# A change to a kernel

A Trainium2 kernel in Tile. Each change is traced through the code before it is run; then its result is given, and at the end why.

## The inputs

From the reference program:

~~~python
kernel_name = 'mk_adj_preln_d2_adj_1024_c7a37e'
def setup_inputs(seed: int = 0):
    np.random.seed(seed)
    _w = jnp.asarray
    def _rec_inputs():
        import jax
        import jax.numpy as jnp
        _gk = jax.random.key(seed)
        x = 7.22e-05 + 1 * jax.random.normal(jax.random.fold_in(_gk, 1), (2708, 1024), jnp.float32)
        _w = (1.0 + jnp.arange(2708, dtype=jnp.float32)) ** -0.5
        _w = _w / _w.mean()
        _pij = jnp.clip(0.0118168 * _w[:, None] * _w[None, :], 0.0, 1.0)
        _a = jax.random.uniform(jax.random.fold_in(_gk, 2), (2708, 2708)) < _pij
        adj = _a.astype(jnp.int32)
        return x, adj
    x, adj = _rec_inputs()
    def _L0_gnn_setup():
        import jax, jax.numpy as jnp
        import numpy as np
        N, D, O = (8192, 1024, 1024)
        key = jax.random.key(seed)
        ks = jax.random.split(key, 6)
        s = 1.0 / np.sqrt(D)
        x = jax.random.normal(ks[0], (N, D), dtype=jnp.float32)
        adj = jax.random.randint(ks[1], (N, N), 0, 2, dtype=jnp.int32)
        Wf = jax.random.normal(ks[2], (D, D), dtype=jnp.float32) * s
        Wg = jax.random.normal(ks[3], (D, D), dtype=jnp.float32) * s
        W = jax.random.normal(ks[4], (D, O), dtype=jnp.float32) * s
        bf = jnp.zeros((D,), dtype=jnp.float32)
        bg = jnp.zeros((D,), dtype=jnp.float32)
        bW = jnp.zeros((O,), dtype=jnp.float32)
        return {'x': x, 'adj': adj, 'Wf': Wf, 'bf': bf, 'Wg': Wg, 'bg': bg, 'W': W, 'bW': bW}
    _L0_gnn_all = _L0_gnn_setup()
    _L0_gnn_in = {k: v for k, v in _L0_gnn_all.items() if k in ('Wf', 'bf', 'Wg', 'bg', 'W', 'bW', )}
    del _L0_gnn_all
    def _L1_gnn_setup():
        import jax, jax.numpy as jnp
        import numpy as np
        N = 8192
        F_IN = 1024
        F_OUT = 1024
        ALPHA = 0.2
        NEG_INF = -9000000000000000.0
        key = jax.random.key(seed)
        k0, k1, k2, k3, k4 = jax.random.split(key, 5)
        input = jax.random.normal(k0, (N, F_IN), dtype=jnp.float32)
        W = jax.random.normal(k1, (F_IN, F_OUT), dtype=jnp.float32) * np.sqrt(2.0 / (F_IN + F_OUT)).astype(np.float32)
        a1 = jax.random.normal(k2, (F_OUT, 1), dtype=jnp.float32) * 0.05
        a2 = jax.random.normal(k3, (F_OUT, 1), dtype=jnp.float32) * 0.05
        adj = jax.random.randint(k4, (N, N), 0, 2, dtype=jnp.int32)
        return {'input': input, 'adj': adj, 'W': W, 'a1': a1, 'a2': a2}
    _L1_gnn_all = _L1_gnn_setup()
    _L1_gnn_in = {k: v for k, v in _L1_gnn_all.items() if k in ('W', 'a1', 'a2', )}
    del _L1_gnn_all
    return {
        "x": x,
        "adj": adj,
        "L0_gnn_Wf": _L0_gnn_in["Wf"],
        "L0_gnn_bf": _L0_gnn_in["bf"],
        "L0_gnn_Wg": _L0_gnn_in["Wg"],
        "L0_gnn_bg": _L0_gnn_in["bg"],
        "L0_gnn_W": _L0_gnn_in["W"],
        "L0_gnn_bW": _L0_gnn_in["bW"],
        "L1_gnn_W": _L1_gnn_in["W"],
        "L1_gnn_a1": _L1_gnn_in["a1"],
        "L1_gnn_a2": _L1_gnn_in["a2"],
    }
~~~

## The kernel

This version passes the check below. Parts that the changes do not touch are left out, as marked.

~~~python
from contextlib import ExitStack
import concourse.bass as bass
import concourse.tile as tile
from concourse import mybir
from concourse.masks import make_identity
from concourse._compat import with_exitstack
FP = mybir.dt.float32
BF = mybir.dt.bfloat16
I32 = mybir.dt.int32
AF = mybir.ActivationFunctionType
OP = mybir.AluOpType
AX = mybir.AxisListType
BIG = 2.0 ** 100
EPS = 1e-5
ALPHA = 0.2
P = 128
W = 512
B32 = 32
M1, M5, M6, M7, M3, M2, M4 = range(7)
BY_SCORES = (M1, M6, M5, M2, M7, M3, M4)
class InOrder:
    class Engine:
        def __init__(self, owner, engine):
            self.owner, self.engine = owner, engine
        def __getattr__(self, name):
            f = getattr(self.engine, name)
            def issue(*a, **k):
                i = f(*a, **k)
                return self.owner.tc.keep_in_program_order(i) if self.owner.hold else i
            return issue
    def __init__(self, tc):
        self.tc, self.nc, self.hold = tc, tc.nc, False
        self.vector = self.Engine(self, tc.nc.vector)
    def __getattr__(self, name):
        return getattr(self.nc, name)
# ... lines 36 to 51 left out
):
    nc = InOrder(tc)
    N, D = x.shape
    NC = D // P
    NH = NC // 2
    NP = N // W
    NM = P // 2
    NY = N - NP * W - P
    assert NP == 5 and 0 < NY <= B32 and NY % 2 == 0
    width = [W + NM, W + NM, W + NY, W, W]
    base = [sum(width[:p]) for p in range(NP)]
    F = W // P
    MONO, TINY = F * NP, F * NP + 1
    NT = TINY + 1
# ... lines 66 to 68 left out
    places = [[(slice(0, P), start_of_tile(t))] for t in range(MONO)]
    places.append([(slice(0, NM), base[0] + W), (slice(NM, P), base[1] + W)])
    places.append([(slice(B32 * g, B32 * g + NY), base[2] + W) for g in range(P // B32)])
    pieces = [[(t, P) for t in full(p)] + ([(MONO, NM), (MONO, NM), (TINY, NY)][p:p + 1] if p < 3 else [])
              for p in range(NP)]
    first_col = [sum(len(q) for q in pieces[:p]) for p in range(NP)]
    NCOL = sum(len(q) for q in pieces)
    HALF = first_col[1] + F
    col_of = {t: first_col[p] + i for p in reversed(range(NP)) for i, (t, _) in enumerate(pieces[p])}
    pairs = [(t, t + 1) for t in range(0, MONO, 2)]
    NQ = len(pairs)
    pair_of = {t: (t // 2, t % 2) for t in range(MONO)}
    LEFT = NQ
    units = pairs + [(MONO, TINY)]
    order_of_units = [(q, k) for k in range(2) for q in range(NQ)] + [(LEFT, 0), (LEFT, 1)]
    WX, HX = width[0], width[0] // 2
    consts = ctx.enter_context(tc.tile_pool(name="consts", bufs=1))
    slots = ctx.enter_context(tc.tile_pool(name="slots", bufs=54))
    strm = ctx.enter_context(tc.tile_pool(name="strm", bufs=12))
    gts = ctx.enter_context(tc.tile_pool(name="gts", bufs=1))
    stats = ctx.enter_context(tc.tile_pool(name="stats", bufs=4))
    psum = ctx.enter_context(tc.tile_pool(name="psum", bufs=8, space=bass.MemoryType.PSUM))
    dram = ctx.enter_context(tc.tile_pool(name="dram", bufs=1, space=bass.MemoryType.DRAM))
    def slot(name, shape=(P, WX), dt=FP):
        return slots.tile(list(shape), dt, tag="slot", name=name)
    def stream(name, shape=(P, D), dt=FP):
        return strm.tile(list(shape), dt, tag="strm", name=name)
    def in_16(o, i):
        n = o.shape[0]
        k = n // 16 * 16
        return [(o, i)] if n in (k, 1) or not k or i.shape[0] != n else [(o[:k], i[:k]), (o[k:], i[k:])]
    def load(o, i):
        for a, b in in_16(o, i):
            tc.keep_in_program_order(nc.sync.dma_start(a, b))
    def store(o, i):
        for a, b in in_16(o, i):
            nc.gpsimd.dma_start(a, b)
    def bank(name, shape=(P, W), dt=FP):
        return psum.tile(list(shape), dt, tag="bank", name=name)
    def both(name):
        return [gts.tile([P, NH * WX], FP, tag=f"gt{e}", name=f"{name}{e}") for e in range(2)]
    hs_d = [dram.tile([P, 8, NH, P], FP, name=f"hs_d{q}") for q in range(NQ)]
    groups = [[q, q + 1] for q in range(0, NQ, 2)]
    group_of = {q: (i, j) for i, g in enumerate(groups) for j, q in enumerate(g)}
    assert sorted(group_of) == list(range(NQ))
    hg_d = [[dram.tile([P, 7, len(g), W], FP, name=f"hg{l}_d{i}") for i, g in enumerate(groups)] for l in range(2)]
    hsl_d = dram.tile([P, 2, NH, P], FP, name="hsl_d")
    hgl_d = [dram.tile([P, 2, W + P], FP, name=f"hgl{l}_d") for l in range(2)]
    md_d = dram.tile([P, 7, NH, W], FP, name="md_d")
    wt_d = [dram.tile([P, 4, NH, W], FP, name=f"wt{l}_d") for l in range(2)]
    mk_d = [dram.tile([P, NQ + 1, 2, width[p]], BF, name=f"mk_d{p}") for p in range(NP)]
    x1_d = [dram.tile([P if t < TINY else NY, D], FP, name=f"x1_d{t}") for t in range(NT)]
    ident = consts.tile([P, P], FP, name="ident")
    make_identity(nc, ident)
    identb = consts.tile([P, P], BF, name="identb")
    nc.vector.tensor_copy(identb, ident)
    eps = consts.tile([P, 1], FP, name="eps")
    nc.vector.memset(eps, EPS)
    ones = consts.tile([P, P], FP, name="ones")
    nc.vector.memset(ones, 1.0)
    tinyT = consts.tile([P, 2, NH, B32], FP, name="tinyT")
    picks = []
    for name, gs in (("pick_lo", (0, 1)), ("pick_hi", (0, 2, 3))):
        t = consts.tile([P, P], FP, name=name)
        cols = lambda g: ident[:, B32 * g:B32 * (g + 1)]
        nc.gpsimd.tensor_tensor(t[:, :B32], cols(gs[0]), cols(gs[1]), OP.add)
        for g in gs[2:]:
            nc.gpsimd.tensor_tensor(t[:, :B32], t[:, :B32], cols(g), OP.add)
        for g in range(1, P // B32):
            nc.gpsimd.tensor_copy(t[:, B32 * g:B32 * (g + 1)], t[:, :B32])
        picks.append(t)
    carry = consts.tile([P, 2, NH, P], FP, name="carry")
    flip = [0]
    def copy(o, i):
        flip[0] ^= 1
        (nc.vector.tensor_copy if flip[0] else nc.scalar.copy)(o, i)
    later, credit = [], [0.0]
    def put(us, go, fetch=None, takes_psum=False, ready=None):
        later.append([us, fetch, go, takes_psum, ready])
    def one():
        for it in later[:2]:
            if it[1]:
                it[1]()
                it[1] = None
        us, _, go = later.pop(0)[:3]
        go()
        return us
    def behind(us, psum_free=False):
        credit[0] = min(credit[0] + us, 2 * us)
        while later and credit[0] > 0 and (psum_free or not later[0][3]) and (not later[0][4] or later[0][4]()):
            credit[0] -= one()
    def flush():
        while later:
            one()
    wab = [consts.tile([P, D], FP, name=f"wab{k}") for k in range(2)]
    def row_to_all(v, t):
        load(t, bass.AP(tensor=v.tensor, offset=v.offset, ap=[[0, P], [1, D]]))
        return t
    junk = consts.tile([P, W], BF, name="junk")
    def dot(o, a, b, more=0.0):
        n = o.shape[0]
        part = stats.tile([P, 2], FP, name="part")
        for e in range(2):
            nc.vector.scalar_tensor_tensor(junk[:n], a[e], 1.0, b[e], op0=OP.mult, op1=OP.mult, accum_out=part[:n, e:e + 1])
        nc.vector.scalar_tensor_tensor(o, part[:n, 0:1], more, part[:n, 1:2], op0=OP.add, op1=OP.add)
    def halves(t):
        return [t[:, e * W:(e + 1) * W] for e in range(2)]
    def row_halves(name, from_stream=False):
        return halves(stream(name)) if from_stream else [slot(name)[:, :W] for _ in range(2)]
    def spread(o, cols):
        at = 0
        for g in range(0, len(cols), 4):
            ps = bank("sp_ps")
            w = 0
            for cl in cols[g:g + 4]:
                n = cl.shape[0]
                nc.tensor.transpose(ps[:, w:w + n], cl.to_broadcast([n, P]), ident[:n, :n])
                w += n
            copy(o[:, at:at + w], ps[:, :w])
            at += w
    def add(o, a, b):
        nc.vector.tensor_tensor(o, a, b, OP.add)
    def sub(o, a, b):
        nc.vector.tensor_tensor(o, a, b, OP.subtract)
    def columns_of(p, col):
        return [col[:n, i:i + 1] for i, (_, n) in enumerate(pieces[p])]
    def load_rows_of(t, o, a):
        for e in range(2):
            if t == TINY:
                nc.gpsimd.memset(o[e], 0.0)
            for ps, r in places[t]:
                load(o[e][ps], a[r:r + ps.stop - ps.start, e * W:(e + 1) * W])
    def by_quarters(a, r, e):
        return [(slice(B32 * g, B32 * g + NY), a[r:r + NY, e * W + g * P:e * W + (g + 1) * P]) for g in range(P // B32)]
    of_rows = {}
    def moments(t):
        n = t[0].shape[0]
        st = stats.tile([P, 2, 6], FP, name="bn")
        for e in range(2):
            nc.vector.bn_stats(st[:n, e], t[e])
        mv = stats.tile([P, 2], FP, name="mv")
        nc.vector.bn_aggr(mv[:n], st[:n].rearrange("p a b -> p (a b)"))
        rs = stats.tile([P, 2], FP, name="rs")
        nc.scalar.activation(rs[:n, :1], mv[:n, 1:2], AF.Sqrt, bias=eps[:n])
        of_rows[id(t)] = mv, rs
    def normalize(t, into=None):
        n = t[0].shape[0]
        if id(t) not in of_rows:
            moments(t)
        mv, rs = of_rows.pop(id(t))
        nc.vector.reciprocal(rs[:n, :1], rs[:n, :1])
        nc.vector.tensor_scalar(rs[:n, 1:], mv[:n, :1], rs[:n, :1], -1.0, op0=OP.mult, op1=OP.mult)
        for e in range(2):
            nc.scalar.activation((into or t)[e], t[e], AF.Relu, bias=rs[:n, 1:], scale=rs[:n, :1])
    def left_h(l, hm, ht):
        for e in range(2):
            store(hgl_d[l][:, e, :W], hm[e])
            for d in range(NH):
                g = slice(B32 * d, B32 * (d + 1))
                store(hgl_d[l][g, e, W:], ht[e][g, d * P:(d + 1) * P])
    def pair_h(l, q, ha, hb):
        n = P
        on = nc.vector if l else nc.gpsimd
        g1, g2 = stream("g1", (P, 2, W)), stream("g2", (P, 2, W))
        s1, s2, s3, s4 = g1[:n, 0], g1[:n, 1], g2[:n, 0], g2[:n, 1]
        on.tensor_tensor(s1, ha[1], hb[1], OP.add)
        on.tensor_tensor(s2, s1, ha[0], OP.subtract)
        on.tensor_tensor(s3, ha[0], ha[1], OP.subtract)
        on.tensor_tensor(s4, hb[0], s2, OP.subtract)
        i, j = group_of[q]
        for m, h in ((M1, ha[0]), (M2, hb[0]), (M4, hb[1])):
            store(hg_d[l][i][:n, m, j], h)
        store(hg_d[l][i][:n, M5:M6 + 1, j], g1[:n])
        store(hg_d[l][i][:n, M7:M3 + 1, j], g2[:n])
    u = consts.tile([P, NC], FP, name="u")
    v = consts.tile([P, NC], FP, name="v")
    c0 = consts.tile([P, 1], FP, name="c0")
    r_ = consts.tile([P, NCOL], FP, name="r")
    vb = [None, None]
    made, turned_tiles = set(), set()
    def make_pairs():
        xs, hT = {}, {}
        def fetch(q):
            xs[q] = []
            for t in units[q]:
                xs[q].append(row_halves("x"))
                load_rows_of(t, xs[q][-1], x)
        def norms(q):
            for k in range(2):
                normalize(xs[q][k])
        def rows(q):
            left_h(0, *xs[q]) if q == LEFT else pair_h(0, q, *xs[q])
        def turned(q, k, e):
            t = units[q][k]
            ps = bank("h_ps", (P, NH, P))
            for c in range(NH):
                nc.tensor.transpose(ps[:, c, :], xs[q][k][e][:, c * P:(c + 1) * P], ident)
            for i, (s, n) in enumerate(pieces[0]):
                if s == t:
                    o = first_h[e].rearrange("p (c i) -> p c i", c=NH)[:, :, i * P:i * P + n]
                    nc.vector.tensor_copy(o, ps[:, :, :n])
            return ps
        def transposes(q):
            if q == LEFT:
                two = stream("hsl", (P, 2, NH, P))
                for e in range(2):
                    nc.scalar.copy(two[:, e], turned(q, 0, e))
                    nc.scalar.copy(tinyT[:, e], turned(q, 1, e)[:, :, :B32])
                store(hsl_d.rearrange("p e c j -> p (e c j)"), two.rearrange("p e c j -> p (e c j)"))
            else:
                ts = [stream("hsT", (P, 2, NH, P)) for _ in range(4)]
                hT[q] = ts, lambda i: ts[i // 2][:, i % 2]
                for k, e, i in ((0, 0, 0), (0, 1, 3), (1, 0, 7), (1, 1, 6)):
                    nc.scalar.copy(hT[q][1](i), turned(q, k, e))
            turned_tiles.update(units[q])
        def sums(q):
            if q == LEFT:
                return
            ts, i = hT.pop(q)
            at = {m: i(k) for k, m in enumerate(BY_SCORES)}
            add(at[M5], i(7), at[M4])
            sub(at[M6], at[M5], at[M1])
            sub(at[M7], at[M1], i(7))
            sub(at[M3], at[M2], at[M6])
            for g, t in enumerate(ts):
                store(hs_d[q][:, 2 * g:2 * g + 2].rearrange("p m c j -> p (m c j)"), t.rearrange("p m c j -> p (m c j)"))
        def dots(q):
            for k, t in enumerate(units[q]):
                c = col_of[t]
                dot(r_[:, c:c + 1], xs[q][k], [vb[e][:, :W] for e in range(2)], c0)
                if t == MONO:
                    nc.gpsimd.dma_start(r_[:NM, HALF:HALF + 1], r_[NM:, c:c + 1])
        def drop(q, what):
            seen.setdefault(q, set()).add(what)
            if len(seen[q]) == 2:
                xs.pop(q)
        def last(q):
            sums(q)
            drop(q, "sums")
            made.add(q)
        def bias(q):
            dots(q)
            drop(q, "dots")
        seen = {}
        put_norms = lambda q: put(4.2, lambda: norms(q), lambda: fetch(q))
        put_rows = lambda q: put(0.5, lambda: rows(q))
        put_dots = lambda q: put(3.2, lambda: bias(q), ready=lambda: vb[0] is not None)
        todo = [0, 1, LEFT] + list(range(2, NQ))
        put_norms(todo[0])
        for i, q in enumerate(todo):
            if i + 1 < len(todo):
                put_norms(todo[i + 1])
            put_rows(q)
            put(0.5, lambda q=q: transposes(q), takes_psum=True)
            if i > 1:
                put_dots(q)
            put(2.7 if q != LEFT else 0.0, lambda q=q: last(q))
            if i == 1:
                put_dots(todo[0])
                put_dots(todo[1])
    def make_until(q):
        while min(q, NQ - 1) not in made:
            one()
    def load_rows(w, c, name):
        t = stream(name)
        load(t, w[c * P:(c + 1) * P, :])
        return t
    wgT, wfT, M, m_left = [None, None], {}, {}, {}
    def fetch_wg(b):
        return [load_rows(wg, 4 * b + i, "wg") for i in range(4)]
    def transposed_wg(b, ws):
        wgT[b] = [slot(f"wgT{c}_{b}")[:, :W] for c in range(NC)]
        turn = lambda ps, c, i: nc.tensor.transpose(ps[:, i * P:(i + 1) * P], ws[i][:, c * P:(c + 1) * P], ident)
        if b == 0:
            ps = [bank("wT_ps") for _ in range(NC)]
# ... lines 344 to 354 left out
    def bias_of_g(i, ws):
        dot(u[:, i:i + 1], halves(ws[i % 4]), halves(bfb))
    def transposed_wf(a):
        wt = rows_of_wf.pop(a)
        wfT[a] = [slot(f"wfT{a}_{e}", (P, NH, P)) for e in range(2)]
        for e in range(2):
            ps = bank("wT_ps", (P, NH, P))
            for c in range(NH):
                nc.tensor.transpose(ps[:, c, :], wt[:, e * W + c * P:e * W + (c + 1) * P], ident)
            nc.scalar.copy(wfT[a][e], ps)
        dot(v[:, a:a + 1], halves(wt), halves(bgb))
    def side_of_q(m, k, s):
        m_left[m, k] = s
        store(md_d[:, m, k, :], s)
    def half_row_of_M(a, b):
        ps = bank("M_ps")
        for c in range(NC):
            nc.tensor.matmul(ps, wfT[a][c // NH][:, c % NH, :], wgT[b][c], start=(c == 0), stop=(c == NC - 1))
        M[a, b] = slot(f"M{a}_{b}")[:, :W]
        nc.scalar.copy(M[a, b], ps)
        if b == 0:
            side_of_q(M1 if a < NH else M2, a % NH, M[a, b])
    def left_of_q(k):
        a11, a12, a21, a22 = M.pop((k, 0)), M.pop((k + NH, 0)), M.pop((k, 1)), M.pop((k + NH, 1))
        s1, s2, s4 = (slot(f"ms{i}")[:, :W] for i in range(3))
        add(s1, a21, a22)
        side_of_q(M5, k, s1)
        sub(s2, s1, a11)
        side_of_q(M6, k, s2)
        sub(s4, a12, s2)
        side_of_q(M3, k, s4)
        sub(a21, a11, a21)
        side_of_q(M7, k, a21)
        side_of_q(M4, k, a22)
# ... lines 389 to 394 left out
    later[0][1]()
    later[0][1] = None
    bfb = row_to_all(bf, wab[0])
    transposed_wg(0, ws)
# ... lines 399 to 407 left out
            for g in range(2):
                spread(vb[g][:, :W], [v[:, 4 * g + j:4 * g + j + 1] for j in range(4)])
            ws = fetch_wg(1)
        bias_of_g(a, ws)
        if a == NH + 2:
            transposed_wg(1, ws)
        behind(2.0 if a < NH else 5.0, True)
    for k in range(NH):
        for a in (k, k + NH):
            half_row_of_M(a, 1)
            wfT.pop(a)
            behind(5.5, True)
        left_of_q(k)
    while not turned_tiles.issuperset(t for t, _ in pieces[0]):
        one()
    def accumulate(left, right, K, h, order, then, evict, name, prepare={}, rate=0.0, by_k=False, more={}):
        acc = {}
        at = {M1: "x", M2: "x", M5: "y", M3: "y", M6: "z", M7: "z", M4: "v" if by_k else "z"}
        for m in order:
            start = at[m] not in acc
            if start:
                acc[at[m]] = [bank(f"{name}{at[m]}{d}") for d in range(NH)]
            ps = [t[:, :h] for t in acc[at[m]]]
            for k, d in ([(k, d) for k in range(K) for d in range(NH)] if by_k else
                         [(k, d) for d in range(NH) for k in range(K)]):
                nc.tensor.matmul(ps[d], left(m, k, d), right(m, k), start=(start and k == 0),
                                 stop=(k == K - 1 and m not in more), skip_group_check=True)
                if by_k and d == NH - 1 and k % 3 == 2:
                    behind(rate)
                if by_k and d == NH - 1 and k == K // 2 and (m, k) in more:
                    more[m, k]()
                if not by_k and k == K - 1:
                    evict[m](d, ps[d])
                    behind(rate)
            if by_k:
                if m in more:
                    more[m](ps)
                for d in range(NH):
                    evict[m](d, ps[d])
                behind(rate)
            if m in prepare:
                prepare[m]()
            if m in then:
                then[m]()
    def in_pairs(name):
        return [slot(f"{name}_{g}", (P, 2, HX)) for g in range(2)]
    def project_q(p, then={}):
        w = width[p]
        h = w // 2
        R = first_h if p == 0 else both("hT")
        lo, hi = (t.rearrange("p (c i) -> p c i", c=NH) for t in R)
        o = 0
        for t, n in pieces[p]:
            if p == 0:
                break
            for e, side in enumerate((lo, hi)):
                s = side[:, :, o:o + n]
                if t == TINY:
                    nc.scalar.copy(s, tinyT[:, e, :, :NY])
                elif t == MONO:
                    load(s, hsl_d[:, e, :, NM:])
                else:
# ... lines 470 to 476 left out
        def second():
            for g in range(2):
                sub(lo[:, 2 * g:2 * g + 2, :h], hi[:, 2 * g:2 * g + 2, h:w], T1[g][:, :, :h])
        def fourth():
            sub(hi[:, :, :h], hi[:, :, :h], lo[:, :, :h])
        B = [in_pairs(f"B{m}") for m in range(7)]
        m1, m15, u2 = in_pairs("m1"), in_pairs("m15"), in_pairs("u2")
        part = lambda t, d: t[d // 2][:, d % 2, :h]
        L = {}
        def left(m, k, d):
            if m not in L:
                L.clear()
                if p == 0:
                    L[m] = [m_left.pop((m, k)) for k in range(NH)]
                else:
                    two = [stream(f"md{m}", (P, 2, W)) for _ in range(2)]
                    for g in range(2):
                        load(two[g], md_d[:, m, 2 * g:2 * g + 2, :])
                    L[m] = [two[k // 2][:, k % 2] for k in range(NH)]
            return L[m][k][:, d * P:(d + 1) * P]
        def right(m, k):
            return {M1: lo[:, k, :h], M2: hi[:, k, :h], M3: hi[:, k, h:w], M5: T1[k // 2][:, k % 2, :h],
                    M6: lo[:, k, :h], M7: lo[:, k, h:w], M4: hi[:, k, :h]}[m]
        def plus(o, a, bias, b):
            nc.vector.scalar_tensor_tensor(o, a, bias, b, op0=OP.add, op1=OP.add)
        def sides(m):
            for g in range(2):
                i = lambda t: t[g][:, :, :h]
                if m == M3:
                    sub(i(B[M5]), i(u2), i(B[M1]))
                elif m == M7:
                    sub(i(B[M6]), i(B[M3]), i(B[M5]))
                    sub(i(B[M7]), i(B[M3]), i(u2))
                else:
                    sub(i(B[M4]), i(B[M2]), i(B[M6]))
# ... lines 512 to 529 left out
        def fetch(q):
            a = stream("adj_i", (P, k4, 2, P), I32)
            b = slot("adj_t", (P, 2, P), I32) if tail else None
            raw[q] = a, b
            body = adj[r0:r0 + k4 * P].rearrange("(i p) j -> p i j", p=P)
            last = adj[r0 + k4 * P:r0 + w]
            if q < LEFT:
                j0 = start_of_tile(pairs[q][0])
                load(a.rearrange("p i k j -> p i (k j)"), body[:, :, j0:j0 + 2 * P])
                if tail:
                    load(b[:tail].rearrange("p k j -> p (k j)"), last[:, j0:j0 + 2 * P])
                return
            for k, at, j, n in ((0, 0, base[0] + W, NM), (0, NM, base[1] + W, NM), (1, 0, base[2] + W, NY)):
                load(a[:, :, k, at:at + n], body[:, :, j:j + n])
                if tail:
                    load(b[:tail, k, at:at + n], last[:, j:j + n])
        def negate(o, i):
            nc.vector.tensor_scalar(o, i, 0.0, -BIG, op0=OP.is_le, op1=OP.mult)
# ... lines 548 to 579 left out
    def first_masks(p, step):
        fetch, convert, turn = makers[p]
        if step == 0:
            fetch(0)
            fetch(1)
        elif step == 1:
            convert(0)
        else:
            turn(0)
    def load_mask(p, q, k):
        mt = slot("maskl", (P, WX), BF)
        w = width[p]
        load(mt[:, :w], mk_d[p][:, q, k, :])
        return mt
    def column_max(p, acc, between=None):
        m = stats.tile([P, 5], FP, name="mcol")
# ... lines 596 to 608 left out
    def inverse_sums(p, acc):
        w = width[p]
        r = slot("rr")
        for o in range(0, w, w // 2):
            ps = bank("sum_ps")[:, :w // 2]
            nc.tensor.matmul(ps, ones, acc[:, o:o + w // 2], start=True, stop=True)
            nc.vector.reciprocal(r[:, o:o + w // 2], ps)
        return r
    exps, LAG = [0], 2
    def exps_until(n):
        while exps[0] < n:
            one()
    def total(p, sm, s, n, start):
        w = width[p]
        if start:
            nc.vector.tensor_copy(sm[:, :w], s[:, :w])
        else:
            add(sm[:n, :w], sm[:n, :w], s[:n, :w])
    def aggregate(l, p, S, sm, then={}, rate=3.0):
# ... lines 628 to 637 left out
        def second():
            exps_until(2 * NQ + 2 + LAG)
            for q in range(NQ):
                sub(wa_(q)[:, hi], wb_(q)[:, hi], wa_(q)[:, hi])
            for q in range(NQ):
                sub(wa_(q)[:, lo], wb_(q)[:, hi], t1(q))
        def fourth():
            for q in range(NQ):
                sub(wb_(q)[:, lo], wb_(q)[:, lo], wa_(q)[:, lo])
        hc = {}
        def left(m, q, d):
            i, j = group_of[q]
            if (m, i) not in hc:
                hc[m, i] = stream("hc", (P, 2, W))
                load(hc[m, i], hg_d[l][i][:, m])
            return hc[m, i][:, j, d * P:(d + 1) * P]
        def left_over(ps, e, s, start=False):
            two = stream("hl", (P, W + P))
            load(two, hgl_d[l][:, e])
            for d in range(NH):
                nc.tensor.matmul(ps[d], two[:, d * P:(d + 1) * P], S[MONO][:, s], start=start, stop=False,
                                 skip_group_check=True)
            for d in range(NH):
                g = slice(B32 * d, B32 * d + NY)
                nc.tensor.matmul(ps[d], two[g, W:], S[TINY][g, s], start=False, stop=True, skip_group_check=True)
        def into_m15():
            ps = [bank(f"gw{d}")[:, :h] for d in range(NH)]
            left_over(ps, 1, hi, True)
            for d in range(NH):
                add(get("m15", d), ps[d], get("m15", d))
        def right(m, q):
            if m == M5:
                return t1(q)
            s = wa_(q) if m in (M1, M6, M7) else wb_(q)
            return s[:, hi if m in (M3, M7) else lo]
        G = [None, None]
        tmp = {}
        part = lambda t, d: t[d // 2][:, d % 2, :h]
        def g(e, d, s):
            if G[0] is None:
                G[:] = both("gT")
            return G[e].rearrange("p (c i) -> p c i", c=NH)[:, d, s]
        def get(name, d):
            if name not in tmp:
                tmp[name] = in_pairs(name)
            return part(tmp[name], d)
# ... lines 684 to 691 left out
        of = lambda e, s: G[e].rearrange("p (c i) -> p c i", c=NH)[:, :, s]
        by = lambda s, k: inverse[0][:, s].rearrange("p (o i) -> p o i", o=1).to_broadcast([P, NH, k])
        def scale():
            for e, s, k in ((0, slice(0, w), w), (1, hi, h)):
                nc.gpsimd.tensor_tensor(of(e, s), of(e, s), by(s, k), OP.mult)
# ... lines 697 to 703 left out
    def right_of_W(l, k, los, his):
        b11, b12, b21, b22 = los[:, :W], los[:, W:], his[:, :W], his[:, W:]
        t1 = slot("wT1")[:, :W]
        sub(t1, b12, b11)
        sub(b12, b22, b12)
        sub(b22, b22, t1)
        sub(b21, b21, b22)
        for i, s in enumerate((t1, b22, b12, b21)):
            store(wt_d[l][:, i, k, :], s)
    def load_W(l, m):
        ts = [stream("w", (P, 2, W)) for _ in range(2)]
        for g, t in enumerate(ts):
            if m in (M1, M2, M3):
                r, c = (2 * g * P, 0) if m == M1 else ((2 * g + NH) * P, 0 if m == M2 else W)
                load(t, w_in[l][r:r + 2 * P, c:c + W].rearrange("(k p) o -> p k o", p=P))
            else:
                load(t, wt_d[l][:, {M5: 0, M6: 1, M7: 2, M4: 3}[m], 2 * g:2 * g + 2, :])
        return [ts[k // 2][:, k % 2] for k in range(NH)]
    def project(l, p, G, finish, then={}, by_pair=False, rate=2.0):
        col = lambda i: [t[:, :, i * P:(i + 1) * P] for t in G]
        todo = [(full(p)[i], full(p)[i + 1], col(i), col(i + 1)) for i in range(0, F, 2)]
# ... lines 725 to 734 left out
        lefts = []
# ... lines 736 to 764 left out
        copy1 = nc.vector.tensor_copy if by_pair and l == 0 else nc.scalar.copy
        for group, left in (zip([[t] for t in todo], [[t] for t in lefts]) if by_pair else [(todo, lefts)]):
            acc, tmp = {}, {}
            for m in (M1, M2, M5, M6, M3, M7, M4):
                start = m in (M1, M5, M6)
                w_ = ws.pop(m) if m in ws else load_W(l, m)
                which = "x" if m in (M1, M2) else "y" if m in (M5, M3) else "z"
                for i, (ta, tb, _, _) in enumerate(group):
# ... lines 773 to 782 left out
                    if m == M1:
                        copy1(t(M1), ps)
                    elif m == M2:
                        finish(ta, 0, ps)
                    elif o is None:
                        add(t(m), ps, t(M1))
                    elif join is None:
                        add(t(o), ps, t(o))
                        finish(tb if m != M3 else ta, 0 if m == M4 else 1, t(o))
                    else:
                        finish(tb if m != M3 else ta, 0 if m == M4 else 1, ps)
                    if join and m == M6:
                        join(tb, 1, t(M5))
                        join(ta, 1, t(M6))
                        join(tb, 0, t(M1))
                    behind(rate)
                if other and m in (M1, M2, M5, M3):
                    for_other(m, w_)
                if m in then:
                    then.pop(m)()
    wa = consts.tile([P, 2, NC], FP, name="wa")
    f = [consts.tile([P, n], FP, name=f"f{k}") for k, n in enumerate((NCOL, NT))]
    f2s = consts.tile([P, NT], FP, name="f2s")
    for k in range(2):
        nc.vector.memset(f[k], 0.0)
    def prepare_W():
        ab, rows = [], {}
        def fetch(l, k):
            if l == 1 and not ab:
                for k2, a in enumerate((a1, a2)):
                    row_to_all(a, wab[k2])
                ab.extend(halves(t) for t in wab)
            rows[l, k] = [load_rows(w_in[l], c, "w_rows") for c in (k, k + NH)]
        def go(l, k):
            two = rows.pop((l, k))
            if l == 1:
                for i, c in enumerate((k, k + NH)):
                    for j in range(2):
                        dot(wa[:, j, c:c + 1], halves(two[i]), ab[j])
            right_of_W(l, k, *two)
        for l in range(2):
            for k in range(NH):
                put(2.7 if l == 0 else 8.0, lambda l=l, k=k: go(l, k), lambda l=l, k=k: fetch(l, k))
    def spread_wa():
        for k in range(2):
            spread(wab[k], [wa[:, k, c:c + 1] for c in range(NC)])
    known = set()
    mx = [None] * NP
    def once(q, k):
        return NY if units[q][k] == TINY else P
    def raise_max(p, q, k, mk):
        w, n = width[p], once(q, k)
        if mx[p] is None:
            mx[p] = slot(f"mx{p}")
            nc.gpsimd.memset(mx[p], -2 * BIG)
        t = units[q][k]
        nc.vector.scalar_tensor_tensor(mx[p][:n, :w], mk[:n], f[1][:n, t:t + 1], mx[p][:n, :w], op0=OP.add, op1=OP.max)
    def put_max(p, q):
        for k in range(2):
            mk = []
            put(0.7, lambda k=k, mk=mk: raise_max(p, q, k, mk[0][:, :width[p]]),
                lambda k=k, mk=mk: mk.append(load_mask(p, q, k)))
    def scores(p, B):
        w = width[p]
        h = w // 2
        lo, hi = slice(0, h), slice(h, w)
        fetch, convert, turn = makers[p]
        rb = slot("rb")
        spread(rb, columns_of(p, r_[:, first_col[p]:]))
        acc = slot("acc")
        S = [None] * NT
        rate = (0.6, 1.0, 0.65, 0.65, 0.65)[p]
        lefts = {}
        def product(q, m, ps, start):
            n, i = P, BY_SCORES.index(m)
            if i % 2 == 0:
                t = stream("As", (P, 2, NH, P))
                lefts[q] = t
                k = min(2, 7 - i)
                load(t[:, :k].rearrange("p m c j -> p (m c j)"),
                     hs_d[q][:, i:i + k].rearrange("p m c j -> p (m c j)"))
            for c in range(NH):
                nc.tensor.matmul(ps[:n, :h], lefts[q][:, i % 2, c, :n], B[m][c // 2][:, c % 2, :h],
                                 start=(start and c == 0), stop=(c == NH - 1), skip_group_check=True)
        def finish(q, s, k):
            n, mk = once(q, k), mk_sb[p, q]
            nc.vector.scalar_tensor_tensor(s[:, :w], s[:, :w], 0.0, mk[:, k, :w], op0=OP.max, op1=OP.add)
            if q == 0 and k == 0:
                nc.vector.tensor_copy(acc[:, :w], s[:, :w])
            else:
                nc.vector.tensor_tensor(acc[:n, :w], acc[:n, :w], s[:n, :w], OP.max)
            if q in known:
                raise_max(p, q, k, mk[:n, k, :w])
        def last(q, sb, Z, m1):
            n = P
            product(q, M4, Z, False)
            add(sb[:n, lo], Z[:n, :h], m1[:n, lo])
            finish(q, sb, 1)
            mk_sb.pop((p, q))
            behind(rate, True)
        nc.hold = True
        left_over = None
        for q in range(NQ):
            n = P
            make_until(q + 2)
            if q + 2 <= LEFT:
                fetch(q + 2)
            sa, sb = slot("Sa"), slot("Sb")
            S[pairs[q][0]], S[pairs[q][1]] = sa, sb
            X, Y, Z = (bank(f"s{k}") for k in "xyz")
            m1, t = slot("sm1"), slot("st")
            product(q, M1, X, True)
            for s in (lo, hi):
                add(m1[:n, s], X[:n, :h], rb[:n, s])
            if left_over:
                left_over()
            product(q, M6, Z, True)
            add(t[:n, lo], Z[:n, :h], m1[:n, hi])
            behind(rate, True)
            product(q, M5, Y, True)
            add(t[:n, hi], Y[:n, :h], m1[:n, hi])
            if q + 1 <= LEFT:
                convert(q + 1)
            behind(rate, True)
            product(q, M2, X, False)
            add(sa[:n, lo], X[:n, :h], rb[:n, lo])
            behind(rate, True)
            product(q, M7, Z, False)
            add(sb[:n, hi], Z[:n, :h], t[:n, hi])
            behind(rate, True)
            product(q, M3, Y, False)
            add(sa[:n, hi], Y[:n, :h], t[:n, lo])
            finish(q, sa, 0)
            if q + 1 <= LEFT:
                turn(q + 1)
            behind(2 * rate, True)
            left_over = lambda q=q, sb=sb, Z=Z, m1=m1: last(q, sb, Z, m1)
        sm, st = slot("Sa"), slot("Sb")
        S[MONO], S[TINY] = sm, st
        X, Y, Z = (bank(f"s{k}") for k in "xyz")
# ... lines 923 to 925 left out
        def part(ps, e, m, start):
            for c in range(NH):
                nc.tensor.matmul(ps[:, :h], t[:, e, c], B[m][c // 2][:, c % 2, :h], start=(start and c == 0),
                                 stop=(c == NH - 1), skip_group_check=True)
# ... lines 930 to 932 left out
        for c in range(NH):
            for g, (e, m) in enumerate(((0, M1), (1, M2), (0, M5), (1, M3))):
                nc.tensor.matmul(Z[B32 * g:B32 * (g + 1), :h], tinyT[:, e, c], B[m][c // 2][:, c % 2, :h], start=(c == 0),
                                 stop=(c == NH - 1), skip_group_check=True)
        nc.scalar.copy(zs[:, :h], Z[:, :h])
        part(X, 1, M2, False)
        add(sm[:, lo], X[:, :h], rb[:, lo])
        behind(rate, True)
        part(Y, 0, M5, True)
        part(Y, 1, M3, False)
        add(sm[:, hi], Y[:, :h], m1[:, hi])
        finish(LEFT, sm, 0)
        for s, pick in zip((lo, hi), picks):
            V = bank("sv")
            nc.tensor.matmul(V[:, :h], pick, zs[:, :h], start=True, stop=True)
            add(st[:, s], V[:, :h], rb[:, s])
        finish(LEFT, st, 1)
        mk_sb.pop((p, LEFT))
        behind(rate, True)
        nc.hold = False
        return S, acc
    def softmax(p, S, m):
# ... lines 955 to 957 left out
        def step(q, k):
            s = S[units[q][k]]
            sub(s[:, :w], s[:, :w], mb[:, :w])
            nc.scalar.activation(s[:, :w], s[:, :w], AF.Exp)
        order = order_of_units
        exps[0] = 0
        def go(i):
            if i < len(order):
                step(*order[i])
            if i >= LAG:
                q, k = order[i - LAG]
                total(p, sm, S[units[q][k]], once(q, k), i == LAG)
            exps[0] += 1
        later[:0] = [[1.4, None, (lambda i=i: go(i)), False, None] for i in range(len(order) + LAG)]
        return sm
    def shifts1(p, between=None):
# ... lines 974 to 976 left out
        z, m, c, d = (stats.tile([P, 5], FP, name=nm)[:, :k] for nm in ("z", "m1", "none", "m2"))
# ... lines 978 to 987 left out
    def rows_done(t, xt):
        done_rows[t] = xt
        def dots(k):
            c = t if k else col_of[t]
            dot(f[k][:, c:c + 1], done_rows[t], halves(wab[k]))
            if k == 1:
                nc.vector.tensor_scalar(f2s[:, t:t + 1], f[1][:, t:t + 1], ALPHA, None, op0=OP.mult)
            elif t == MONO:
                nc.gpsimd.dma_start(f[0][:NM, HALF:HALF + 1], f[0][NM:, c:c + 1])
# ... lines 997 to 999 left out
        if panel_of[t] == NP - 1:
            done_rows[t] = row_halves("h_last")
            normalize(xt, done_rows[t])
            if whole and q == NQ - 1:
                tc.keep_in_program_order(nc.scalar.activation(stats.tile([P, 1], FP, name="warm"), eps, AF.Exp))
# ... lines 1005 to 1015 left out
        def met():
            known.add(q)
            for p in range(NP):
                if generated[p] > q:
                    put_max(p, q)
# ... lines 1021 to 1030 left out
    def halves_of_tiny(name):
        t = slot(name)[:, :2 * P].rearrange("p (e j) -> p e j", e=2)
        nc.gpsimd.memset(t, 0.0)
        return [t[:, e] for e in range(2)]
    def bias_of_W(o, n, k):
        return bass.AP(tensor=bw.tensor, offset=bw.offset + o, ap=[[0, n], [1, k]])
    def finish0(p):
        xs, seen = {}, {}
        def start(ts):
            for t in ts:
                if p == NP - 1:
# ... lines 1042 to 1054 left out
        def go(t, e, c):
            add(xs[t][e], c, xs[t][e])
            if t == TINY:
                for ps, o in by_quarters(x1_d[t], 0, e):
                    store(o, xs[t][e][ps])
            else:
                store(x1_d[t][:, e * W:(e + 1) * W], xs[t][e])
            seen[t] = seen.get(t, 0) + 1
            if seen[t] == 2 and t == TINY:
                put(0.5, lambda: rows_of_tiny())
            elif seen[t] == 2:
                rows_done(t, xs[t])
        def rows_of_tiny():
            xs[TINY] = row_halves("x_res")
            for e in range(2):
                nc.gpsimd.memset(xs[TINY][e], 0.0)
                for ps, _ in places[TINY]:
                    nc.gpsimd.dma_start(xs[TINY][e][ps], x1_d[TINY][:, e * W:(e + 1) * W])
            rows_done(TINY, xs[TINY])
        def join(t, e, c):
            add(xs[t][e], xs[t][e], c)
# ... lines 1076 to 1078 left out
    before, spreaded = {}, []
# ... lines 1080 to 1082 left out
        def go(q, mk):
            n, t = P, pairs[q][0]
            before[t] = slot("P")
            s = before[t][:n, :w]
            nc.scalar.activation(s, f1b[:n, :w], AF.Identity, bias=f2s[:n, t:t + 1], scale=ALPHA)
            nc.vector.scalar_tensor_tensor(s, f1b[:n, :w], f[1][:n, t:t + 1], s, op0=OP.add, op1=OP.max)
            add(s, s, mk[0][:n, :w])
# ... lines 1090 to 1094 left out
    def take_max(p):
        got["m"] = column_max(p, got["acc"])
    def take_softmax(p):
        got["sm"] = softmax(p, got["S"], got["m"])
    B = project_q(0, {M1: lambda: first_masks(0, 0), M2: lambda: first_masks(0, 1), M7: lambda: first_masks(0, 2)})
    G = {}
    for p in range(NP):
        got["S"], got["acc"] = scores(p, B)
        generated[p] = NQ + 1
        S = got["S"]
        hooks = {M1: lambda p=p: take_max(p), M2: lambda p=p: take_softmax(p)}
        if p + 1 < NP:
            B = project_q(p + 1, hooks)
# ... lines 1108 to 1125 left out
    def weights1(p, z, m, shift):
        w = width[p]
        ub, vb1, sm = slot("ub"), slot("vb1"), slot("sm")
        def spreads():
            spread(ub, columns_of(p, z))
            spread(vb1, columns_of(p, m))
# ... lines 1132 to 1136 left out
        S = [None] * NT
# ... lines 1138 to 1169 left out
    def finish1(p):
        xs = {}
        def start(ts):
            for t in ts:
                if t == TINY:
                    xs[t] = halves_of_tiny("x1_res")
                    for e in range(2):
                        for ps, i in by_quarters(x1_d[t], 0, e):
                            load(xs[t][e][ps], i)
                    continue
                xs[t] = row_halves("x1_res", p < NP - 1)
                for e in range(2):
                    load(xs[t][e], x1_d[t][:, e * W:(e + 1) * W])
        def go(t, e, c):
            o = slot("o")[:, :c.shape[1]]
            nc.scalar.activation(o, c, AF.Relu)
            add(xs[t][e], xs[t][e], o)
            if t == TINY:
                for ps, to in by_quarters(out, places[t][0][1], e):
                    store(to, xs[t][e][ps])
                return
            for ps, r in places[t]:
                store(out[r:r + ps.stop - ps.start, e * W:(e + 1) * W], xs[t][e][ps])
        return start, None, go
    def take_shifts(p):
        flush()
        got["zm"] = shifts1(p)
    def take_weights(p):
        got["P"] = weights1(p, *got["zm"])
# ... lines 1199 to 1206 left out
_INS = ["x", "adj", "L0_gnn_Wf", "L0_gnn_bf", "L0_gnn_Wg", "L0_gnn_bg", "L0_gnn_W", "L0_gnn_bW",
        "L1_gnn_W", "L1_gnn_a1", "L1_gnn_a2"]
_OUTS = [((2708, 1024), "float32")]
def kernel(**inputs):
# ... lines 1211 to 1217 left out
    for name in _INS:
        a = _np.ascontiguousarray(inputs[name])
        arrays[f"in_{name}_dram"] = a
        args.append(nc.dram_tensor(f"in_{name}_dram", a.shape, _mybir.dt.from_np(a.dtype), kind="ExternalInput").ap())
    for i, (shape, dtype) in enumerate(_OUTS):
        dt = _mybir.dt.from_np(_np.dtype(dtype))
        args.append(nc.dram_tensor(f"out_{i}_dram", shape, dt, kind="ExternalOutput").ap())
# ... lines 1225 to 1230 left out
~~~

## The check

Each version is built for the chip and then run in the instruction-level simulator with its race detector on. The run must end, and the outputs must be finite and agree with the reference within bounds. A version can fail by a data race, a semaphore race, a deadlock, NaN or inf, wrong values, a read of memory that it has not written, or a refusal by the build. The simulator fills memory that was never written with NaN and refuses most reads of bytes that still belong to an earlier tile. Tile gives a tile its slot at its first write; tiles of one tag take their slots in the order in which the code first writes them, while other ready work may be reordered; a deadlock over slots is found when the kernel is built. The race detector takes semaphore waits and drains, with what follows from them, as order. Queue order serves between TensorE's matmuls and transposes, except in the row-tile case below; on another engine it does not order a compute instruction's write after an earlier compute instruction's read, whatever the distance. It also counts as data races, when nothing orders them, two engines on one PSUM bank and 32-partition quadrant, reads included; two matmuls from different row tiles of one tiling mode into one bank and quadrant; and two Pool instructions in which different Q7 cores both read or both write the same 16 partitions, the cores being counted from each operand's start partition. A wait on an engine's compute instruction covers its earlier compute instructions. Most reads of SBUF or PSUM bytes last written under another tensor's name are refused, padding included.

## Change 1, to the kernel above

~~~diff
--- before.py
+++ after.py
@@ -127,16 +127,6 @@
     ones = consts.tile([P, P], FP, name="ones")
     nc.vector.memset(ones, 1.0)
     tinyT = consts.tile([P, 2, NH, B32], FP, name="tinyT")
-    picks = []
-    for name, gs in (("pick_lo", (0, 1)), ("pick_hi", (0, 2, 3))):
-        t = consts.tile([P, P], FP, name=name)
-        cols = lambda g: ident[:, B32 * g:B32 * (g + 1)]
-        nc.gpsimd.tensor_tensor(t[:, :B32], cols(gs[0]), cols(gs[1]), OP.add)
-        for g in gs[2:]:
-            nc.gpsimd.tensor_tensor(t[:, :B32], t[:, :B32], cols(g), OP.add)
-        for g in range(1, P // B32):
-            nc.gpsimd.tensor_copy(t[:, B32 * g:B32 * (g + 1)], t[:, :B32])
-        picks.append(t)
     carry = consts.tile([P, 2, NH, P], FP, name="carry")
     flip = [0]
     def copy(o, i):
@@ -245,7 +235,9 @@
     c0 = consts.tile([P, 1], FP, name="c0")
     r_ = consts.tile([P, NCOL], FP, name="r")
     vb = [None, None]
+    in_scores, now = [False], [0]
     made, turned_tiles = set(), set()
+    fresh = {}
     def make_pairs():
         xs, hT = {}, {}
         def fetch(q):
@@ -285,6 +277,8 @@
             if q == LEFT:
                 return
             ts, i = hT.pop(q)
+            if in_scores[0]:
+                fresh[q] = ts
             at = {m: i(k) for k, m in enumerate(BY_SCORES)}
             add(at[M5], i(7), at[M4])
             sub(at[M6], at[M5], at[M1])
@@ -319,7 +313,8 @@
             if i + 1 < len(todo):
                 put_norms(todo[i + 1])
             put_rows(q)
-            put(0.5, lambda q=q: transposes(q), takes_psum=True)
+            put(0.5, lambda q=q: transposes(q), takes_psum=True,
+                ready=lambda q=q: not in_scores[0] or q == LEFT or q <= now[0] + 1)
             if i > 1:
                 put_dots(q)
             put(2.7 if q != LEFT else 0.0, lambda q=q: last(q))
@@ -420,6 +415,16 @@
         left_of_q(k)
     while not turned_tiles.issuperset(t for t, _ in pieces[0]):
         one()
+    picks = []
+    for name, gs in (("pick_lo", (0, 1)), ("pick_hi", (0, 2, 3))):
+        t = consts.tile([P, P], FP, name=name)
+        cols = lambda g: ident[:, B32 * g:B32 * (g + 1)]
+        nc.gpsimd.tensor_tensor(t[:, :B32], cols(gs[0]), cols(gs[1]), OP.add)
+        for g in gs[2:]:
+            nc.gpsimd.tensor_tensor(t[:, :B32], t[:, :B32], cols(g), OP.add)
+        for g in range(1, P // B32):
+            nc.gpsimd.tensor_copy(t[:, B32 * g:B32 * (g + 1)], t[:, :B32])
+        picks.append(t)
     def accumulate(left, right, K, h, order, then, evict, name, prepare={}, rate=0.0, by_k=False, more={}):
         acc = {}
         at = {M1: "x", M2: "x", M5: "y", M3: "y", M6: "z", M7: "z", M4: "v" if by_k else "z"}
@@ -851,11 +856,13 @@
         spread(rb, columns_of(p, r_[:, first_col[p]:]))
         acc = slot("acc")
         S = [None] * NT
-        rate = (0.6, 1.0, 0.65, 0.65, 0.65)[p]
+        rates = (0.6, 1.0, 0.65, 0.65, 0.65)
         lefts = {}
         def product(q, m, ps, start):
             n, i = P, BY_SCORES.index(m)
-            if i % 2 == 0:
+            if q in fresh:
+                lefts[q] = fresh[q][i // 2]
+            elif i % 2 == 0:
                 t = stream("As", (P, 2, NH, P))
                 lefts[q] = t
                 k = min(2, 7 - i)
@@ -879,12 +886,14 @@
             add(sb[:n, lo], Z[:n, :h], m1[:n, lo])
             finish(q, sb, 1)
             mk_sb.pop((p, q))
+            fresh.pop(q, None)
             behind(rate, True)
-        nc.hold = True
+        nc.hold = in_scores[0] = True
         left_over = None
         for q in range(NQ):
-            n = P
-            make_until(q + 2)
+            n, now[0] = P, q
+            make_until(q + 1)
+            rate = 1.7 if NQ - 1 not in made else rates[p]
             if q + 2 <= LEFT:
                 fetch(q + 2)
             sa, sb = slot("Sa"), slot("Sb")
~~~

### Trace

1. Hunks in the diff's order.
 - `picks` leaves the constants section: two `consts` tiles, written by GpSimd from `ident`.
 - New state: `in_scores`, `now`, `fresh`.
 - `sums(q)`: with `in_scores[0]` set, the four `hsT` tiles (tag `strm`, 12 slots) are kept in `fresh[q]`.
 - `transposes(q)` gets a `ready` condition.
 - `picks` comes back before `accumulate`.
 - `rates` replaces `rate`.
 - `product` takes its left operand from `fresh[q]` instead of loading `As` from `hs_d[q]`.
 - `last` pops `fresh[q]`.
 - `in_scores` is set with `nc.hold`; `make_until(q + 2)` becomes `make_until(q + 1)`; `rate` is computed per iteration.

2. Moved `picks`. They read `ident`, written long before. The only printed reader is `zip((lo, hi), picks)` in `scores`, called after the move. The loop uses the same names, operands and engine. SBUF-only operands on GpSimd are legal. Its temporary `t` at the outer level is not a free variable of the printed nested functions, which bind their own `t`. The `cols` lambda is called immediately. Nothing is read before it is written.

3. Are the contents of `fresh[q]` laid out as `As` was? `sums` uses `at = {m: i(k) for k, m in enumerate(BY_SCORES)}` with `i(k) = ts[k // 2][:, k % 2]`. `product` uses `fresh[q][i // 2]` and then `[:, i % 2, c, :n]`. M1 is i=0, tile 0 half 0. M2 is i=3, tile 1 half 1. M3 is i=5, tile 2 half 1. M4 is i=6, tile 3 half 0, which `transposes` filled from (k=1, e=1). `i(7)` is used by no `product`. The shape (P, 2, NH, P) equals that of `As`. The values are the ones stored in `hs_d`.

4. Is `fresh[q]` complete before a product reads it? The entry is set at the top of `sums`, but the four `add`/`sub` calls are traced in the same call, before any product. Those Vector writes, the ScalarE copies and the matmul reads touch one named tile, so Tile makes the waits. Nothing writes the tile afterwards; the stores only read it.

5. Can `fresh` appear in the middle of q's products, leaving `lefts` mixed? Iteration q-1 runs `make_until(q)`, so unit q is made before iteration q begins. Units 0 and 1 are transposed before `project_q(0)`: the `while not turned_tiles.issuperset` loop needs tiles 0 to 3 and MONO, and LEFT comes after 1 in `todo`. The `last` items of 0 and 1 precede LEFT's transposes, so both are made with `in_scores` false and use the old load from `hs_d`. Unit 2 in iteration 1 is the first that can be fresh, unless it was made earlier. M4 of q runs in iteration q+1 before `fresh.pop(q, None)`. No mixture arises.

6. Is everything made in time? Iteration 8 calls `make_until(9)`; `todo` is 0, 1, LEFT, 2..9, so LEFT's `hsl_d` and `tinyT` are made before unit 2. `make_until` clips with `min(q, NQ - 1)`. Its `one()` ignores `ready`, so the condition cannot stall it. For p=0 `spread(rb, ...)` precedes the loop and needs the dots of 0, 1 and LEFT. The first two precede LEFT's transposes. The third is next in `later`, takes no PSUM, and has `vb` ready, so a `behind` in `project_q(0)` can take it; the diff leaves that part alone. `ready` is not yet active there, as `in_scores[0]` is false.

7. Panels 1 to 4: is `fresh` stale? All units are made in panel 0, and `last` pops each one; the call for q=9 lies in lines partly left out, where the pending `left_over` must run. The later loads read `hs_d[q]`, whose stores are still issued in `sums`. DRAM tile dependencies order them.

8. Count of `strm` slots, where a deadlock would arise. Steady iteration q, at the top: `fresh[q-1]` holds only tile 3, since tiles 0 to 2 had their last product (M3) in iteration q-1; that is 1. `fresh[q]` is 4. `adj_i` of q+1, not converted yet, is 1. `make_until(q+1)` adds 4: total 10. `fetch(q+2)` adds one: 11 of 12. The g1/g2 of `pair_h` are transient: GpSimd writes them and stores drain them, depending on no later score instruction. `ready` blocks `transposes(q+2)` while `now[0]` is q, so a third full set cannot enter.

9. After `left_over` of q-1, tile 3 is free; after M6 of q, tile 0 of `fresh[q]` is free. At `convert(q+1)` the count is 3 + 4 + 2 = 9, leaving 3 slots. Convert is left out; its own use is not known.

10. The turn of the queue, q=8, if `prepare_W` follows the pairs. Popping `last(9)` may prefetch two `w_rows`. Then 1 (`fresh[7]` tile 3) + 4 + 4 + 1 (`adj_i` 9) + 2 = 12, and `fetch(10)` asks for a 13th. Is this a cycle? The load waits for a slot. `product(8, M1)` reads `fresh[8]`, the m1 adds follow on Vector, and `left_over` of 7 reads `fresh[7][3]` with Z. None of these needs the blocked load, since the left operands no longer come from the sync queue. Tile 3 is released and `adj_i` gets it. The Vector operations held in program order before that point do not read `adj_i` 10; `convert(10)` comes in the next iteration.

11. Next, `behind` prefetches w_rows(0,1) and then runs go(0,0). Live tiles are 4+4+2+2 = 12, so the prefetch waits for slots, at the latest those of w_rows(0,0). Those are released by go(0,0)'s Vector subs and stores, which do not read the prefetched tiles. The later gos repeat the pattern. This closes too.

12. The `slot` tag, 54 slots: near q=6, B takes 14, S 12, rb and acc 2, xs of three units 12, masks and temporaries about 5, so about 45. Later xs residence meets a larger S, but by q=8 all xs are done. Unseen convert and turn slots add a few. No overrun is shown.

13. PSUM: `transposes` run by `make_until` come before X, Y, Z of q are written, with Z of q-1 still live. Inside `behind` X, Y, Z and perhaps the old Z are live: at most 4 of 8 banks plus transients. `h_ps` is drained by ScalarE and, for panel 0, by Vector on the same tile, which Tile serializes by bank.

14. `rate` is assigned before `last` or any `behind` in the loop reads it, and survives the loop for the LEFT part. `nc.hold = in_scores[0] = True` sets both targets. `prepare_W` work may shift a little later; whether its consumers are preceded by a flush lies in kernel lines left out, and the shift is about one iteration.

15. Weighing: values and indices agree, and RAW order comes from Tile on named tiles. The riskiest access is `lefts[q] = fresh[q][i // 2]`, held across iterations in a 12-slot tag. It is bounded by `q <= now[0] + 1` and by M4 of q-1 needing no new stream tile. The remaining risk is stream use in unseen convert lines. The forecast is a pass, with a slot deadlock as the alternative.

Verdict before the run: it passes the check (chance of passing: 77 in 100).

### Result

The version passed the check. It also gave the right result on a Trainium2 chip.

## Why change 1 passed

A near version deadlocked:

~~~text
DeadlockException: Deadlock detected!
Tile mcol_10814 (needed by I-10815, InstMemset from kernel.py::28) is waiting for a slot of tag 'mcol' (without tag= or offset=, a tile's tag is its name) of pool 'stats' (bufs=4); all of that tag's slots are held by mcol_2795, mcol_4991, mcol_7074, mcol_9188.
Tile adj_i_1920 (needed by I-1922, InstDMACopy from kernel.py::102) is waiting for a slot of tag 'strm' of pool 'strm' (bufs=12); all of that tag's slots are held by adj_i_1756, hsT_1589, hsT_1590, hsT_1591, hsT_1592, hsT_1720, hsT_1721, hsT_1722, hsT_1723, hsT_1884, hsT_1885, hsT_1887.
[cut]
~~~

From that version to this one:

~~~diff
--- before.py
+++ after.py
@@ -236,5 +236,5 @@
     r_ = consts.tile([P, NCOL], FP, name="r")
     vb = [None, None]
-    in_scores = [False]
+    in_scores, now = [False], [0]
     made, turned_tiles = set(), set()
     fresh = {}
@@ -314,5 +314,6 @@
                 put_norms(todo[i + 1])
             put_rows(q)
-            put(0.5, lambda q=q: transposes(q), takes_psum=True)
+            put(0.5, lambda q=q: transposes(q), takes_psum=True,
+                ready=lambda q=q: not in_scores[0] or q == LEFT or q <= now[0] + 1)
             if i > 1:
                 put_dots(q)
@@ -891,5 +892,5 @@
         left_over = None
         for q in range(NQ):
-            n = P
+            n, now[0] = P, q
             make_until(q + 1)
             rate = 1.7 if NQ - 1 not in made else rates[p]
~~~

The place most likely to break is the `strm` tag: 12 slots, in which `fresh[q] = ts` now keeps four `hsT` tiles from the transposes until the products of q. The rule is the code's slot count: tiles of one tag are first written in program order, so with all of the tag's slots held a later one waits for a release.

The near version's message lists 12 holders: one `adj_i`, two full `hsT` sets and three tiles of a third. The fourth, likely hsT_1886, is first written only in `sums`, so `behind` had run a unit's transposes ahead of its `sums`. Likely the holders are units q+3, q+4 and q+5, with adj_i_1756 for q+1, while `fetch(q + 2)` asks for adj_i_1920. What kept the first set from release is that its products come only in later iterations; the `mcol` line is likely a consequence.

This version adds `ready=lambda q=q: not in_scores[0] or q == LEFT or q <= now[0] + 1`, and `now[0]` follows the loop. `behind` stops at transposes of q+2, and `make_until(q + 1)`, which ignores `ready`, does not reach them. At the top of a steady iteration there are 1 tile of q-1, 4 of q, 4 of q+1 and one `adj_i`: 10, then 11 after the fetch.

The trace in hindsight. The forecast was right. Step 8 decided it: "a third full set cannot enter", counted as 1 + 4 + 4 + 1 = 10, then 11. Step 6 adds that `one()` ignores `ready`.

Step 11's count "Live tiles are 4+4+2+2 = 12" fits the first `behind` of the iteration, which ends `last(7)` and is reached through `left_over()` before M6 of unit 8, so tile 0 of `fresh[8]` is still needed. At the `behind` after M6 the count would be one lower.

Steps 10 and 11 assume the place of `prepare_W` in the queue, which is left out; steps 9 and 12 rest on unseen convert and turn lines, and step 14 on a possible flush. The pass settles those slot doubts for this build.

To carry over. When a change keeps streamed tiles alive for a later consumer, count the tag's slots with the background queue run as far ahead as its guards allow, partly written sets included, and check which path ignores the guard.
